# A change to a kernel

A Trainium2 kernel in raw Bass. Each change is traced through the code before it is run; then its result is given, and at the end why.

## The inputs

The reference program's inputs, by name, type and shape:

~~~text
x: float32 [8, 256, 256]
ctx_1024: float32 [8, 256, 256]
g_xattn: float32 [1]
g_ffn: float32 [1]
L0_xattn_Wq: float32 [256, 256]
L0_xattn_Wk: float32 [256, 256]
L0_xattn_Wv: float32 [256, 256]
L0_ffn_Wg: float32 [8, 256]
L0_ffn_W1: float32 [8, 512, 256]
L0_ffn_b1: float32 [8, 512]
L0_ffn_A1: float32 [8, 16, 256]
L0_ffn_B1: float32 [8, 512, 16]
L0_ffn_W2: float32 [8, 256, 512]
L0_ffn_b2: float32 [8, 256]
L0_ffn_A2: float32 [8, 16, 512]
L0_ffn_B2: float32 [8, 256, 16]
L0_ffn_W3: float32 [8, 512, 256]
L0_ffn_b3: float32 [8, 512]
L0_ffn_A3: float32 [8, 16, 256]
L0_ffn_B3: float32 [8, 512, 16]
~~~

## The kernel

This version passes the check below. Parts that the changes do not touch are left out, as marked.

~~~python
from contextlib import ExitStack
import numpy as np
import concourse.bass as bass
from concourse import mybir
F32 = mybir.dt.float32
F32R = mybir.dt.float32r
BF16 = mybir.dt.bfloat16
I32 = mybir.dt.int32
U32 = mybir.dt.uint32
ALU = mybir.AluOpType
ACT = mybir.ActivationFunctionType
AX = mybir.AxisListType.X
P = 128
B, S, D = 8, 256, 256
E, HID, R, K = 8, 512, 16, 2
TOK = B * S
NJ = TOK // P
CH = D // P
HC = HID // P
TPB = S // P
NT_SLOTS = TOK * K // P + E - 1
XBUF = 4
KJ = K * NJ
EPS = 1e-5
GAMMA = 0.96875
KINDS = 3
WCOL = CH * HID
UNITS = 2 * KINDS
UC = WCOL // 2
LCOL = D + HID
LROWS = 3 * R
EARLY = 2
NSTAGE = 6
BCOL = 2 * HID + D
C_TRI, C_IOTA, C_SEG = 0, P, 2 * P
C_HI = 3 * P
C_TILE = C_HI + KJ
C_E = C_TILE + NT_SLOTS
C_P = C_E + E
C_PAD = C_P + 1
C_END = C_PAD + 1
def flamingo(nc, x, ctxT, wqkv, tables, mask, gates_in, w_all, lora, biases, wgT, ident_in, consts, out):
    xn2_d = nc.dram_tensor("xn2_rows", (TOK, D + K), F32, kind="Internal").ap()
    out_rows = out.rearrange("b s d -> (b s) d")
    lora_d = nc.dram_tensor("lora_parts", (E, LROWS, KINDS * LCOL), F32, kind="Internal").ap()
    lora_rows = lora_d.rearrange("e (r a) c -> (e r) a c", a=3)
    whole = ExitStack()
    with whole:
        def sb(stack, name, shape, dt=F32):
            return stack.enter_context(nc.sbuf_tensor(name, shape, dt))
        def sem(name):
            return whole.enter_context(nc.semaphore(name))
        bank = [whole.enter_context(nc.psum_tensor(f"bank{i}", [P, 512], F32)) for i in range(8)]
        WH = sb(whole, "WH", [P, E * KINDS * WCOL], F32R)
        WL = sb(whole, "WL", [P, E * KINDS * WCOL], BF16)
        ident = sb(whole, "ident", [P, P])
        cst = sb(whole, "cst", [P, C_END])
# ... lines 58 to 80 left out
        LS = [sb(early, f"LS{i}", [LROWS, LCOL], F32R) for i in range(2)]
# ... lines 82 to 89 left out
        I8 = sb(early, "I8", [P, TPB, 8], U32)
        early.close()
        BB = sb(whole, "BB", [P, E, BCOL])
        gate = sb(whole, "gate", [P, NJ, K])
        gidx = sb(whole, "gidx", [P, NT_SLOTS], U32)
        sidx = sb(whole, "sidx", [P, NT_SLOTS], U32)
        is1 = sb(whole, "is1", [P, NT_SLOTS]); is0 = sb(whole, "is0", [P, NT_SLOTS])
        eid = sb(whole, "eid", [1, NT_SLOTS], I32)
        route = ExitStack()
        tri = sb(route, "tri", [P, P], BF16); ones = sb(route, "ones", [P, P], BF16)
        idxf = sb(route, "idxf", [P, K, NJ])
        OH = sb(route, "OH", [P, K, E, NJ], BF16); H = sb(route, "H", [P, E, NJ], BF16)
        CNT = sb(route, "CNT", [P, E, NJ]); INC = sb(route, "INC", [P, E, NJ])
        ti = sb(route, "ti", [P, E], I32); ts = sb(route, "ts", [P, E], I32)
        nt = sb(route, "nt", [P, E]); tend = sb(route, "tend", [P, E]); base = sb(route, "base", [P, E])
        one8 = sb(route, "one8", [P, E])
        Z = sb(route, "Z", [P, E, NJ]); PO = sb(route, "PO", [P, E, NJ])
        PK = sb(route, "PK", [P, K, E, NJ]); pos = sb(route, "pos", [P, K, NJ])
        posi = sb(route, "posi", [P, KJ], I32); sli = sb(route, "sli", [P, KJ], I32)
        tli = sb(route, "tli", [P, KJ], I32)
        slf = sb(route, "slf", [P, KJ]); tlf = sb(route, "tlf", [P, KJ])
        AT = sb(route, "AT", [P, KJ, 3, NT_SLOTS], BF16)
        BS = [sb(route, f"BS{i}", [P, KJ // 4, P], BF16) for i in range(2)]
        SV = sb(route, "SV", [P, 3, NT_SLOTS]); val = sb(route, "val", [P, NT_SLOTS])
        gof = sb(route, "gof", [P, NT_SLOTS]); nh = sb(route, "nh", [P, NT_SLOTS])
        ET = sb(route, "ET", [1, NT_SLOTS, E]); ef = sb(route, "ef", [1, NT_SLOTS])
        dl = sb(route, "dl", [P, NJ]); e2 = sb(route, "e2", [P, NJ]); den = sb(route, "den", [P, NJ])
        wa = sb(route, "wa", [P, NJ]); wb = sb(route, "wb", [P, NJ])
        route.close()
        tiles = ExitStack()
        xg = [sb(tiles, f"xg{q}", [P, D + K]) for q in range(XBUF)]
        xh = [sb(tiles, f"xh{p}", [P, D], F32R) for p in range(2)]
        xl = [sb(tiles, f"xl{p}", [P, D], F32R) for p in range(2)]
        xb = [sb(tiles, f"xb{p}", [P, D], BF16) for p in range(2)]
        h1 = sb(tiles, "h1", [P, HID])
# ... lines 125 to 131 left out
        s_waited = sem("s_waited")
        s_ktab, s_vtab, s_tab, s_gin, s_cst = sem("s_ktab"), sem("s_vtab"), sem("s_tab"), sem("s_gin"), sem("s_cst")
        s_xload, s_ctx = [sem(f"s_xload{p}") for p in range(2)], [sem(f"s_ctx{p}") for p in range(2)]
        s_stage = [sem(f"s_stage{i}") for i in range(NSTAGE)]
# ... lines 136 to 146 left out
        s_mv2, s_sd2, s_nm2, s_xn2, s_xn2Tp, s_xn2T = (sem("s_mv2"), sem("s_sd2"), sem("s_nm2"), sem("s_xn2"), sem("s_xn2Tp"),
                                                 sem("s_xn2T"))
        s_logit, s_L = sem("s_logit"), sem("s_L")
        s_ln = sem("s_ln")
        s_top, s_two = sem("s_top"), sem("s_two")
        s_r = sem("s_r")
        s_bb = sem("s_bb")
        s_h1b, s_h3b, s_b2g = sem("s_h1b"), sem("s_h3b"), sem("s_b2g")
        s_H, s_rank, s_slots = sem("s_H"), sem("s_rank"), sem("s_slots")
        s_ind, s_bs, s_atj, s_atp = sem("s_ind"), sem("s_bs"), sem("s_atj"), sem("s_atp")
        s_routed, s_e2, s_dl = sem("s_routed"), sem("s_e2"), sem("s_dl")
        s_gates, s_gates_d, s_g0, s_gs = sem("s_gates"), sem("s_gates_d"), sem("s_g0"), sem("s_gs")
        s_xg = [sem(f"s_xg{q}") for q in range(XBUF)]
        s_xT, s_xh, s_xl, s_xb = sem("s_xT"), sem("s_xh"), sem("s_xl"), sem("s_xb")
        s_h1, s_h3, s_silu, s_g = sem("s_h1"), sem("s_h3"), sem("s_silu"), sem("s_g")
        s_gT, s_gh, s_gl, s_gb = sem("s_gT"), sem("s_gh"), sem("s_gl"), sem("s_gb")
        s_y, s_ys = sem("s_y"), sem("s_ys")
        s_scat = [sem(f"s_scat{p}") for p in range(2)]
        block = whole.enter_context(nc.Block())
        pK, pQ, pV, pT, pS, pO = bank[:6]
        pW = bank[6:8]
        pL = pS[:, 3 * P:3 * P + TPB * E]
        def batch_steps(engine, step):
            for s in (0, 1):
                step(s, s % 2, True, s >= 1, False)
            with engine.Fori(1, B // 2) as r:
                for u in range(2):
                    step(2 * r + u, u, True, True, True)
            step(B, 0, False, True, True)
            step(B + 1, 1, False, False, True)
        def tile_steps(engine, step):
            for i in range(NT_SLOTS):
                step(i, i % XBUF, i == 0, i + 1 < NT_SLOTS)
        def half(s, u):
            return (s - u) // 2
        def pos_wait(eng, sm, val):
            if not isinstance(val, int) or val > 0:
                eng.wait_ge(sm, val)
        def settle(eng):
            eng.sem_inc(s_waited, 1)
# ... lines 187 to 193 left out
        def _(sp):
            def load_x(t, u):
                pos_wait(sp, s_x2, t - 1)
                settle(sp)
                sp.dma_start(xs[u][:], x[t]).then_inc(s_xload[u], 16)
            def load_ctx(t, u):
                pos_wait(sp, s_vproj, t - 1)
                settle(sp)
                sp.dma_start(cx[u][:], ctxT[t]).then_inc(s_ctx[u], 16)
# ... lines 203 to 226 left out
            def turn(t, u, more=True, units=True):
                if units:
                    load_units(t - 2, u, 0)
                if more:
                    load_ctx(t, u)
                if units:
                    load_units(t - 2, u, 1)
                    load_units(t - 2, u, 2)
                if more:
                    load_x(t, u)
# ... lines 237 to 245 left out
            turn(B + 1, 1, more=False)
            sp.dma_start(cst[:], consts).then_inc(s_cst, 16)
            sp.wait_ge(s_store, 32 * B)
            sp.wait_ge(s_wl, E * UNITS)
            sp.wait_ge(s_L, B)
            for e in range(E):
                sp.dma_start(BB[:, e, :], biases[e:e + 1, :].to_broadcast([P, BCOL])).then_inc(s_bb, 16)
                if e == 0:
                    sp.wait_ge(s_gates, 1)
# ... lines 255 to 259 left out
        def _(pe):
            pe.wait_ge(s_ktab, 2 * 16)
            def unit(s, u, m):
# ... lines 263 to 267 left out
                L = LS[lb]
# ... lines 269 to 277 left out
            def transposes(src, sig):
                for t in range(TPB):
                    for c in range(CH):
                        last = nc.tensor.transpose(pT[:, c * S + t * P:c * S + (t + 1) * P], src[:, t, c * P:(c + 1) * P],
                                                   ident[:])
                last.then_inc(sig, 1)
            def step(s, u, one, two, three):
                def units(*ms):
                    if two:
                        for m in ms:
                            unit(s - 1, 1 - u, m)
# ... lines 289 to 339 left out
                if one:
                    pos_wait(pe, s_v, s)
                    for t in range(TPB):
                        for c in range(CH):
                            last = nc.tensor.matmul(pV[:, t * D:(t + 1) * D], cx[u][:, c, t * P:(t + 1) * P], wq[:, 2, c, :],
                                                    start=(c == 0), stop=(c == CH - 1))
                    last.then_inc(s_vproj, 1)
                if one:
# ... lines 348 to 351 left out
                    for m in range(2):
                        for c in range(CH):
                            last = nc.tensor.matmul(pQ[:, m * S:(m + 1) * S], wq[:, 0, c, m * P:(m + 1) * P], xnT[:, c, :],
                                                    start=(c == 0), stop=(c == CH - 1))
                    last.then_inc(s_qproj, 1)
                if not final:
                    units(4, 5)
            batch_steps(pe, step)
            Hf = H[:].rearrange("p e j -> p (e j)")
            pe.wait_ge(s_H, 1)
            nc.tensor.matmul(pK[:, 0:P], tri[:], Hf, start=True, stop=True)
            nc.tensor.matmul(pQ[:, 0:P], ones[:], Hf, start=True, stop=True).then_inc(s_rank, 1)
            q = KJ // 4
            for kj in range(KJ):
                if kj % q == 0:
                    pe.wait_ge(s_bs, kj // q + 1)
                    pe.wait_ge(s_atj, kj // q + 1)
                    pe.wait_ge(s_atp, kj // q + 1)
                last = nc.tensor.matmul(pV[:, 0:3 * NT_SLOTS], BS[kj // q % 2][:, kj % q, :],
                                        AT[:, kj].rearrange("p a i -> p (a i)"), start=(kj == 0), stop=(kj == KJ - 1))
                if kj % q == q - 1:
                    last.then_inc(s_slots, 1)
            pX, pH1, pH3, pG, pY = bank[0], bank[1], bank[2], bank[3], bank[4]
            def x_transposes(i, q):
                pe.wait_ge(s_xg[q], 16 * ((i - q) // XBUF + 1))
                if i > 0:
                    pe.wait_ge(s_xh, i)
                    pe.wait_ge(s_xb, i)
                    pe.wait_ge(s_xl, i)
                for c in range(CH):
                    last = nc.tensor.transpose(pX[:, c * P:(c + 1) * P], xg[q][:, c * P:(c + 1) * P], ident[:])
                last.then_inc(s_xT, 1)
            def up(dst, i, p, e, kind, sig):
                pos_wait(pe, s_h1b if kind == 0 else s_h3b, i)
                for part, (lhs, W, ready) in enumerate(((xh, WH, s_xh), (xl, WH, s_xl), (xb, WL, s_xb))):
                    if kind == 0:
                        pe.wait_ge(ready, i + 1)
                    for c in range(CH):
                        last = nc.tensor.matmul(dst[:, :], lhs[p][:, c * P:(c + 1) * P],
                                                W[:, bass.ds(e * (UNITS * UC) + (2 * kind + c) * UC, HID)],
                                                start=(part == 0 and c == 0), stop=(part == 2 and c == CH - 1))
                last.then_inc(sig, 1)
            def g_transposes(i):
                pe.wait_ge(s_g, i + 1)
                for c in range(HC):
                    last = nc.tensor.transpose(pG[:, c * P:(c + 1) * P], g[:, c * P:(c + 1) * P], ident[:])
                last.then_inc(s_gT, 1)
            def down(i, e):
                pos_wait(pe, s_ys, i)
                for part, (lhs, W, ready) in enumerate(((gh, WH, s_gh), (gl, WH, s_gl), (gb, WL, s_gb))):
                    pe.wait_ge(ready, i + 1)
                    for c in range(HC):
                        last = nc.tensor.matmul(pY[:, 0:D], lhs[:, c * P:(c + 1) * P],
                                                W[:, bass.ds(e * (UNITS * UC) + 4 * UC + c * D, D)],
                                                start=(part == 0 and c == 0), stop=(part == 2 and c == HC - 1))
                last.then_inc(s_y, 1)
            regs = [pe.alloc_register(f"expert{q}") for q in range(XBUF)]
            def expert(q):
                return pe.snap(regs[q], min_val=0, max_val=E - 1)
            def read_expert(i, q):
                pe.reg_load(regs[q], eid[0:1, i:i + 1])
            def tile(i, q, first, more):
                p = q % 2
                up(pH1, i, p, expert(q), 0, s_h1)
                if not first:
                    g_transposes(i - 1)
                if more:
                    x_transposes(i + 1, (q + 1) % XBUF)
                up(pH3, i, p, expert(q), 1, s_h3)
                if more:
                    read_expert(i + 1, (q + 1) % XBUF)
                if not first:
                    down(i - 1, expert((q - 1) % XBUF))
            pe.wait_ge(s_routed, 1)
            read_expert(0, 0)
            x_transposes(0, 0)
            tile_steps(pe, tile)
            g_transposes(NT_SLOTS - 1)
            down(NT_SLOTS - 1, expert((NT_SLOTS - 1) % XBUF))
        @block.scalar
        def _(act):
            act.dma_start(gin[:], gates_in).then_inc(s_gin, 16)
            act.wait_ge(s_gin, 16)
            nc.scalar.activation(tg[:], gin[:], ACT.Tanh).then_inc(s_tg, 1)
            act.wait_ge(s_eps, 1)
            def store_factors(part, e0, e1):
                act.dma_start(lora_rows[e0 * R:e1 * R, part, :], lpart[part][e0 * R:e1 * R, :].bitcast(F32)
                              ).then_inc(s_lstore[0 if e0 == 0 else 1], 16)
            def round_factors():
                act.wait_ge(s_lraw, 16)
                nc.scalar.activation(lpart[0], lraw, ACT.Copy).then_inc(s_lhi, 1)
                act.wait_ge(s_lhi, 1)
                store_factors(0, 0, EARLY)
            def pair_factors():
                for part, cols in ((1, lB), (2, lA)):
                    for a, b in cols:
                        last = nc.scalar.activation(lpart[part][:, a:b], lraw[:, a:b], ACT.Copy)
                    last.then_inc(s_lround, 1)
                for part in (1, 2):
                    act.wait_ge(s_lround, part)
                    act.wait_ge(s_lrest[part - 1], KINDS)
                    store_factors(part, 0, EARLY)
            def weight_hi(s, u, m):
                act.wait_ge(s_add, s * UNITS + m + 1)
                nc.scalar.activation(w_dst(WH, s, m), stage[(u * UNITS + m) % NSTAGE][:], ACT.Copy).then_inc(s_wh, 1)
            def normal(src, rs, nm, dst, sig):
                for t in range(TPB):
                    last = nc.scalar.activation(dst[:, t, :], src[:, t, :], ACT.Identity, scale=rs[:, t:t + 1],
                                                bias=nm[:, t:t + 1])
                last.then_inc(sig, 1)
            def step(s, u, one, two, three):
# ... lines 463 to 471 left out
                if three:
                    act.wait_ge(s_xn2Tp, s - 1)
                    nc.scalar.activation(xn2T[:].rearrange("p c t -> p (c t)"), pT[:, :], ACT.Copy).then_inc(s_xn2T, 1)
                    if not two:
                        for m in range(4, UNITS):
# ... lines 477 to 480 left out
                if one:
                    act.wait_ge(s_xnTp, s + 1)
                    nc.scalar.activation(xnT[:].rearrange("p c t -> p (c t)"), pT[:, :], ACT.Copy).then_inc(s_xnT, 1)
                if first:
                    pair_factors()
# ... lines 486 to 490 left out
                if one:
                    act.wait_ge(s_vproj, s + 1)
                    nc.scalar.activation(v[u][:].rearrange("p t d -> p (t d)"), pV[:, :], ACT.Copy).then_inc(s_v, 1)
                if two:
                    act.wait_ge(s_nm2, s)
                    normal(x2, rs2, nm2, xn2, s_xn2)
                if two:
# ... lines 498 to 505 left out
                        act.dma_start(rows_d[rows, 0:D].rearrange("(t p) d -> p t d", p=P), buf[:]).then_inc(s_store, 16)
                    for m in range(4, UNITS if one else 4):
                        weight_hi(s - 1, 1 - u, m)
                    if isinstance(s, int) and s == 1:
                        for part in range(3):
                            store_factors(part, EARLY, E)
            batch_steps(act, step)
            act.wait_ge(s_dl, 1)
            nc.scalar.activation(e2[:], dl[:], ACT.Exp).then_inc(s_e2, 1)
            q = KJ // 4
            for c in range(4):
                act.wait_ge(s_ind, c + 1)
                nc.scalar.activation(AT[:, c * q:(c + 1) * q, 1, :], AT[:, c * q:(c + 1) * q, 2, :], ACT.Copy,
                                     scale=cst[:, C_P:C_P + 1]).then_inc(s_atp, 1)
            pX, pH1, pG = bank[0], bank[1], bank[3]
            def x_parts(i, p):
                act.wait_ge(s_xT, i + 1)
                pos_wait(act, s_h3, i - 1)
                nc.scalar.activation(xh[p][:], pX[:, 0:D], ACT.Copy).then_inc(s_xh, 1)
                nc.scalar.activation(xb[p][:], pX[:, 0:D], ACT.Copy).then_inc(s_xb, 1)
            def g_high(i):
                act.wait_ge(s_gT, i + 1)
                pos_wait(act, s_y, i)
                nc.scalar.activation(gh[:], pG[:, :], ACT.Copy).then_inc(s_gh, 1)
            def g_short(i):
                act.wait_ge(s_gh, i + 1)
                nc.scalar.activation(gb[:], gh[:].bitcast(F32), ACT.Copy).then_inc(s_gb, 1)
            def tile(i, q, first, more):
                p = q % 2
# ... lines 535 to 540 left out
                act.wait_ge(s_h1b, i + 1)
                nc.scalar.activation(h1[:], h1[:], ACT.Silu).then_inc(s_silu, 1)
                e = act.value_load(eid[0:1, i:i + 1], min_val=0, max_val=E - 1)
                act.wait_ge(s_gs, i + 1)
                if i >= 2:
                    act.wait_ge(s_scat[p], 16 * half(i, p))
                nc.scalar.activation(ys[p][:], BB[:, bass.ds(e, 1), 2 * HID:BCOL].rearrange("p o d -> p (o d)"), ACT.Copy,
                                     scale=gs[q]).then_inc(s_b2g, 1)
            act.wait_ge(s_routed, 1)
            act.wait_ge(s_bb, 16 * E)
            x_parts(0, 0)
            tile_steps(act, tile)
            g_high(NT_SLOTS - 1)
            g_short(NT_SLOTS - 1)
        @block.gpsimd
        def _(pool):
            def weight_lo(s, u, m):
                pool.wait_ge(s_wh, s * UNITS + m + 1)
                nc.gpsimd.tensor_tensor(w_dst(WL, s, m), stage[(u * UNITS + m) % NSTAGE][:], w_dst(WH, s, m).bitcast(F32),
                                        ALU.subtract).then_inc(s_wl, 1)
            def rotated(dst, sig):
                nc.gpsimd.tensor_tensor(dst[:, 0, :], tA[:, 0, :], tB[:, 1, :], ALU.subtract).then_inc(sig, 1)
                nc.gpsimd.tensor_tensor(dst[:, 1, :], tA[:, 1, :], tB[:, 0, :], ALU.add).then_inc(sig, 1)
            nc.gpsimd.memset(eps_t[:], EPS).then_inc(s_eps, 1)
            pool.wait_ge(s_lhi, 1)
            for a, b in lB[1:]:
                nc.gpsimd.tensor_tensor(lpart[2][:, a:b], lraw[:, a:b], lpart[0][:, a:b].bitcast(F32), ALU.subtract
                                        ).then_inc(s_lrest[1], 1)
            def step(s, u, one, two, three):
                if one:
                    pool.wait_ge(s_krot, s + 1)
                    if two:
                        pool.wait_ge(s_scores, s)
                    rotated(kT, s_kT)
                if two:
                    for m in range(4):
                        weight_lo(s - 1, 1 - u, m)
                if one:
                    pool.wait_ge(s_qrot, s + 1)
                    rotated(qT, s_qT)
                if two:
                    for m in range(4, UNITS):
                        weight_lo(s - 1, 1 - u, m)
            batch_steps(pool, step)
            pool.wait_ge(s_store, 32 * B)
            q = KJ // 4
            for c in range(4):
                pool.wait_ge(s_ind, c + 1)
                nc.gpsimd.tensor_tensor(AT[:, c * q:(c + 1) * q, 0, :], AT[:, c * q:(c + 1) * q, 2, :],
                                        cst[:, C_HI + c * q:C_HI + (c + 1) * q].unsqueeze(2).to_broadcast([P, q, NT_SLOTS]),
                                        ALU.mult).then_inc(s_atj, 1)
            def gather(i):
                q = i % XBUF
                if i >= XBUF:
                    pool.wait_ge(s_xT, i - XBUF + 1)
                    pool.wait_ge(s_gs, i - XBUF + 1)
                nc.gpsimd.indirect_dma_start(out=xg[q][:], out_offset=None, in_=xn2_d,
                                             in_offset=bass.IndirectOffsetOnAxis(ap=gidx[:, i:i + 1], axis=0)
                                             ).then_inc(s_xg[q], 16)
            def scatter(i):
                p = i % 2
                if i >= 1:
                    pool.wait_ge(s_scat[1 - p], 16 * ((i + p) // 2))
                pool.wait_ge(s_ys, i + 1)
                nc.gpsimd.indirect_dma_start(out=out_rows, out_offset=bass.IndirectOffsetOnAxis(ap=sidx[:, i:i + 1], axis=0),
                                             in_=ys[p][:], in_offset=None, bounds_check=TOK - 1,
                                             oob_is_err=False, compute_op=ALU.add).then_inc(s_scat[p], 16)
            pool.wait_ge(s_routed, 1)
            pool.wait_ge(s_gates_d, 16)
            for i in range(XBUF - 1):
                gather(i)
            for i in range(NT_SLOTS):
                if i + XBUF - 1 < NT_SLOTS:
                    gather(i + XBUF - 1)
                if i >= 1:
                    scatter(i - 1)
            scatter(NT_SLOTS - 1)
        @block.vector
        def _(dve):
            def add(s, u, m):
                n, b = s * UNITS + m, (u * UNITS + m) % NSTAGE
                dve.wait_ge(s_unit, n + 1)
                dve.wait_ge(s_stage[b], 16 * ((n - b) // NSTAGE + 1))
                nc.vector.tensor_tensor(stage[b][:], pW[m % 2][:, :], stage[b][:], ALU.add).then_inc(s_add, 1)
            def rotate(bankt, which, row, sig=None):
                dst = (tA, tB)[row]
                t = tab[:, which + row, :].unsqueeze(1).to_broadcast([P, 2, S])
                last = nc.vector.tensor_tensor(dst[:], bankt[:, :].rearrange("p (m t) -> p m t", m=2), t, ALU.mult)
                if sig is not None:
                    last.then_inc(sig, 1)
            def sums(src, st):
                for t in range(TPB):
                    last = nc.vector.bn_stats(st[:, t, :], src[:, t, :])
                last.then_inc(s_ln, 1)
            def variance(st, mv, sig, n):
                dve.wait_ge(s_ln, n + 1)
                settle(dve)
                for t in range(TPB):
                    last = nc.vector.bn_aggr(mv[:, t, :], st[:, t, :])
                last.then_inc(sig, 1)
            def scale(sd, rs):
                nc.vector.reciprocal(rs[:], sd[:]).then_inc(s_ln, 1)
            def shift(mv, rs, nm, sig, n):
                dve.wait_ge(s_ln, n + 2)
                nc.vector.scalar_tensor_tensor(nm[:], mv[:, :, 0], -1.0, rs[:], ALU.mult, ALU.mult).then_inc(sig, 1)
            dve.wait_ge(s_xload[0], 16)
            sums(xs[0], st1)
# ... lines 648 to 652 left out
            def factor_rests():
                dve.wait_ge(s_lhi, 1)
                for part, a, b in [(1, a, b) for a, b in lA] + [(2, *lB[0])]:
                    nc.vector.tensor_tensor(lpart[part][:, a:b], lraw[:, a:b], lpart[0][:, a:b].bitcast(F32), ALU.subtract
                                            ).then_inc(s_lrest[part - 1], 1)
            def step(s, u, one, two, three):
                first = isinstance(s, int) and s == 0
# ... lines 660 to 680 left out
                if two:
                    dve.wait_ge(s_scores, s)
                    pos_wait(dve, s_out, s - 1)
                    nc.vector.tensor_tensor(ret[:, 0:2 * P], pS[:, 0:2 * P], msk[:], ALU.mult)
                    nc.vector.tensor_tensor(ret[:, 2 * P:3 * P], pS[:, 2 * P:3 * P], msk[:, 0:P], ALU.mult).then_inc(s_ret, 1)
                    weight(0)
                    weight(1)
# ... lines 688 to 723 left out
                if three:
                    dve.wait_ge(s_top, 2 * b + 2)
                    nc.vector.tensor_copy(M2[:, bass.ds(b * TPB, TPB), :], M8[:, :, 0:K]).then_inc(s_two, 1)
                    nc.vector.tensor_copy(I2[:, bass.ds(b * TPB, TPB), :], I8[:, :, 0:K]).then_inc(s_two, 1)
                if one:
                    if first:
# ... lines 730 to 739 left out
            done = [0]
            def then(ins):
                done[0] += 1
                ins.then_inc(s_r, 1)
                dve.wait_ge(s_r, done[0])
            col = lambda c, n: cst[:, c:c + n]
            dve.wait_ge(s_two, 2 * B)
            dve.wait_ge(s_wl, E * UNITS)
            dve.wait_ge(s_store, 32 * B)
            dve.wait_ge(s_cst, 16)
            nc.vector.tensor_tensor(dl[:], M2[:, :, 1], M2[:, :, 0], ALU.subtract).then_inc(s_dl, 1)
            nc.vector.tensor_copy(tri[:], col(C_TRI, P))
            nc.vector.memset(ones[:], 1.0)
            nc.vector.memset(one8[:], 1.0)
            then(nc.vector.tensor_copy(idxf[:], I2[:].rearrange("p j k -> p k j")))
            for k in range(K):
                last = nc.vector.tensor_tensor(OH[:, k], col(C_E, E).unsqueeze(2).to_broadcast([P, E, NJ]),
                                               idxf[:, k].unsqueeze(1).to_broadcast([P, E, NJ]), ALU.is_equal)
            then(last)
            nc.vector.tensor_tensor(H[:], OH[:, 0], OH[:, 1], ALU.add).then_inc(s_H, 1)
            dve.wait_ge(s_e2, 1)
            then(nc.vector.tensor_scalar(den[:], e2[:], 1.0, None, ALU.add))
            then(nc.vector.reciprocal(wa[:], den[:]))
            then(nc.vector.tensor_tensor(wb[:], e2[:], wa[:], ALU.mult))
            nc.vector.tensor_scalar(gate[:, :, 0], wa[:], tg[:, 1:2], None, ALU.mult)
            nc.vector.tensor_scalar(gate[:, :, 1], wb[:], tg[:, 1:2], None, ALU.mult).then_inc(s_gates, 1)
            dve.wait_ge(s_rank, 1)
            flat = lambda t: t[:].rearrange("p e j -> p (e j)")
            then(nc.vector.tensor_copy(flat(CNT), pQ[:, 0:P]))
            then(nc.vector.tensor_tensor_scan(flat(INC), col(C_SEG, P), flat(CNT), 0.0, ALU.mult, ALU.add))
            then(nc.vector.tensor_scalar(ti[:], INC[:, :, NJ - 1], float(P - 1), None, ALU.add))
            then(nc.vector.tensor_scalar(ts[:], ti[:], 7, None, ALU.arith_shift_right))
            then(nc.vector.tensor_copy(nt[:], ts[:]))
            then(nc.vector.tensor_tensor_scan(tend[:], one8[:], nt[:], 0.0, ALU.mult, ALU.add))
            nc.vector.tensor_tensor(base[:], tend[:], nt[:], ALU.subtract)
            then(nc.vector.tensor_tensor(Z[:], INC[:], CNT[:], ALU.subtract))
            then(nc.vector.scalar_tensor_tensor(PO[:], base[:].unsqueeze(2).to_broadcast([P, E, NJ]), float(P), Z[:],
                                                ALU.mult, ALU.add))
            then(nc.vector.tensor_tensor(flat(Z), pK[:, 0:P], flat(PO), ALU.add))
            for k in range(K):
                last = nc.vector.tensor_tensor(PK[:, k], OH[:, k], Z[:], ALU.mult)
            then(last)
            then(nc.vector.reduce_sum(pos[:], PK[:].rearrange("p k e j -> p k j e"), axis=AX))
            posf = pos[:].rearrange("p k j -> p (k j)")
            then(nc.vector.tensor_copy(posi[:], posf))
            nc.vector.tensor_scalar(sli[:], posi[:], P - 1, None, ALU.bitwise_and)
            then(nc.vector.tensor_scalar(tli[:], posi[:], 7, None, ALU.arith_shift_right))
            nc.vector.tensor_copy(slf[:], sli[:])
            then(nc.vector.tensor_copy(tlf[:], tli[:]))
            q = KJ // 4
            for c in range(4):
                r = slice(c * q, (c + 1) * q)
                nc.vector.tensor_tensor(AT[:, r, 2, :], col(C_TILE, NT_SLOTS).unsqueeze(1).to_broadcast([P, q, NT_SLOTS]),
                                        tlf[:, r].unsqueeze(2).to_broadcast([P, q, NT_SLOTS]), ALU.is_equal).then_inc(s_ind, 1)
                if c >= 2:
                    dve.wait_ge(s_slots, c - 1)
                nc.vector.tensor_tensor(BS[c % 2][:], col(C_IOTA, P).unsqueeze(1).to_broadcast([P, q, P]),
                                        slf[:, r].unsqueeze(2).to_broadcast([P, q, P]), ALU.is_equal).then_inc(s_bs, 1)
            then(nc.vector.tensor_tensor(ET[:], cst[0:1, C_TILE:C_TILE + NT_SLOTS].unsqueeze(2).to_broadcast([1, NT_SLOTS, E]),
                                         tend[0:1, :].unsqueeze(1).to_broadcast([1, NT_SLOTS, E]), ALU.is_ge))
            then(nc.vector.reduce_sum(ef[:], ET[:], axis=AX))
            then(nc.vector.tensor_scalar(eid[:], ef[:], float(E - 1), None, ALU.min))
            dve.wait_ge(s_slots, 4)
            then(nc.vector.tensor_copy(SV[:].rearrange("p a i -> p (a i)"), pV[:, 0:3 * NT_SLOTS]))
            nc.vector.tensor_scalar(nh[:], SV[:, 2, :], -1.0, 1.0, ALU.mult, ALU.add)
            then(nc.vector.scalar_tensor_tensor(val[:], SV[:, 0, :], float(P), SV[:, 1, :], ALU.mult, ALU.add))
            then(nc.vector.tensor_scalar(is1[:], val[:], float(TOK), None, ALU.is_ge))
            nc.vector.tensor_scalar(is0[:], is1[:], -1.0, 1.0, ALU.mult, ALU.add)
            then(nc.vector.scalar_tensor_tensor(gof[:], is1[:], -float(TOK), val[:], ALU.mult, ALU.add))
            nc.vector.tensor_copy(gidx[:], gof[:])
            nc.vector.scalar_tensor_tensor(sidx[:], nh[:], col(C_PAD, 1), gof[:], ALU.mult, ALU.add).then_inc(s_routed, 1)
            pX, pH1, pH3, pG, pY = bank[0], bank[1], bank[2], bank[3], bank[4]
            def gates_of(i, q):
                dve.wait_ge(s_xg[q], 16 * ((i - q) // XBUF + 1))
                pos_wait(dve, s_gs, i)
                nc.vector.tensor_tensor(g0, xg[q][:, D:D + 1], is0[:, i:i + 1], ALU.mult).then_inc(s_g0, 1)
                dve.wait_ge(s_g0, i + 1)
                nc.vector.scalar_tensor_tensor(gs[q], xg[q][:, D + 1:D + 2], is1[:, i:i + 1], g0,
                                               ALU.mult, ALU.add).then_inc(s_gs, 1)
            def x_rest(i, p):
                dve.wait_ge(s_xh, i + 1)
                dve.wait_ge(s_xb, i + 1)
                nc.vector.tensor_tensor(xl[p][:], pX[:, 0:D], xh[p][:].bitcast(F32), ALU.subtract).then_inc(s_xl, 1)
            def g_rest(i):
                dve.wait_ge(s_gh, i + 1)
                nc.vector.tensor_tensor(gl[:], pG[:, :], gh[:].bitcast(F32), ALU.subtract).then_inc(s_gl, 1)
            def biased(dst, src, i, e, kind, ready, sig):
                dve.wait_ge(ready, i + 1)
                b = BB[:, bass.ds(e, 1), kind * HID:(kind + 1) * HID].rearrange("p o h -> p (o h)")
                nc.vector.tensor_tensor(dst[:], src[:, :], b, ALU.add).then_inc(sig, 1)
            def product(i, e):
                biased(g, pH3, i, e, 1, s_h3, s_h3b)
                dve.wait_ge(s_silu, i + 1)
                dve.wait_ge(s_h3b, i + 1)
                nc.vector.tensor_tensor(g[:], g[:], h1[:], ALU.mult).then_inc(s_g, 1)
            def result(i, q):
                p = q % 2
                dve.wait_ge(s_y, i + 1)
                dve.wait_ge(s_b2g, i + 1)
                nc.vector.scalar_tensor_tensor(ys[p][:], pY[:, 0:D], gs[q], ys[p][:], ALU.mult, ALU.add).then_inc(s_ys, 1)
            def tile(i, q, first, more):
                p = q % 2
                e = dve.value_load(eid[0:1, i:i + 1], min_val=0, max_val=E - 1)
                if more:
                    gates_of(i + 1, (q + 1) % XBUF)
                pos_wait(dve, s_g, i)
                biased(h1, pH1, i, e, 0, s_h1, s_h1b)
                if not first:
                    g_rest(i - 1)
                if more:
                    x_rest(i + 1, 1 - p)
                product(i, e)
                if not first:
                    result(i - 1, (q - 1) % XBUF)
            dve.wait_ge(s_routed, 1)
            dve.wait_ge(s_bb, 16 * E)
            x_rest(0, 0)
            gates_of(0, 0)
            tile_steps(dve, tile)
            g_rest(NT_SLOTS - 1)
            result(NT_SLOTS - 1, (NT_SLOTS - 1) % XBUF)
def shape_tables():
    f = np.float32
    base = (np.arange(0, D, 2, dtype=f) + f(0.4 * D)) / f(1.4 * D)
    at = np.arange(S, dtype=f)
    scale = np.power(base[None, :], (at[:, None] / f(512.0))).astype(f)
    freqs = (f(1.0) / np.power(f(10000.0), np.arange(D // 2, dtype=f) / f(D // 2))).astype(f)
    angle = (at[:, None] * freqs[None, :]).astype(f)
    sin, cos = np.sin(angle).astype(f), np.cos(angle).astype(f)
    inv = f(1.0) / scale
    tabs = np.stack([cos * scale, sin * scale, cos * inv, sin * inv], 0)
    tabs = np.ascontiguousarray(tabs.transpose(2, 0, 1)).astype(f)
    u, v = np.arange(S, dtype=f)[None, :], np.arange(P, dtype=f)[:, None]
    first = np.where(u >= v, np.power(f(GAMMA), np.maximum(u - v, 0)), 0).astype(f)
    return tabs, first
def routing_constants():
    c = np.zeros((P, C_END), np.float32)
    p = np.arange(P)
    c[:, C_TRI:C_TRI + P] = p[:, None] < p[None, :]
    c[:, C_IOTA:C_IOTA + P] = p[None, :]
    c[:, C_SEG:C_SEG + P] = (p % NJ != 0)[None, :]
    c[:, C_HI:C_HI + KJ] = np.arange(KJ)[None, :]
    c[:, C_TILE:C_TILE + NT_SLOTS] = np.arange(NT_SLOTS)[None, :]
    c[:, C_E:C_E + E] = np.arange(E)[None, :]
    c[:, C_P] = p
    c[:, C_PAD] = TOK + p
    return c
def kernel(**inputs):
# ... lines 888 to 916 left out
    args = [nc.dram_tensor(k, v.shape, mybir.dt.from_np(v.dtype), kind="ExternalInput").ap() for k, v in arrays.items()]
    out = nc.dram_tensor("out", (B, S, D), F32, kind="ExternalOutput").ap()
# ... lines 919 to 922 left out
~~~

## The check

Each version is built for the chip and then run in the instruction-level simulator with its race detector on. The run must end, and the outputs must be finite and agree with the reference within bounds. A version can fail by a data race, a semaphore race, a deadlock, NaN or inf, wrong values, a read of memory that it has not written, or a refusal by the build. The simulator fills memory that was never written with NaN and refuses most reads of bytes that still belong to an earlier tile. The race detector takes semaphore waits and drains, with what follows from them, as order. Queue order serves between TensorE's matmuls and transposes, except in the row-tile case below; on another engine it does not order a compute instruction's write after an earlier compute instruction's read, whatever the distance. It also counts as data races, when nothing orders them, two engines on one PSUM bank and 32-partition quadrant, reads included; two matmuls from different row tiles of one tiling mode into one bank and quadrant; and two Pool instructions in which different Q7 cores both read or both write the same 16 partitions, the cores being counted from each operand's start partition. A wait on an engine's compute instruction covers its earlier compute instructions. Most reads of SBUF or PSUM bytes last written under another tensor's name are refused, padding included.

## Change 1, to the kernel above

~~~diff
--- before.py
+++ after.py
@@ -21,6 +21,7 @@
 NT_SLOTS = TOK * K // P + E - 1
 XBUF = 4
 KJ = K * NJ
+KQ = KJ // 4
 EPS = 1e-5
 GAMMA = 0.96875
 KINDS = 3
@@ -103,16 +104,19 @@
         ti = sb(route, "ti", [P, E], I32); ts = sb(route, "ts", [P, E], I32)
         nt = sb(route, "nt", [P, E]); tend = sb(route, "tend", [P, E]); base = sb(route, "base", [P, E])
         one8 = sb(route, "one8", [P, E])
-        Z = sb(route, "Z", [P, E, NJ]); PO = sb(route, "PO", [P, E, NJ])
-        PK = sb(route, "PK", [P, K, E, NJ]); pos = sb(route, "pos", [P, K, NJ])
+        Z = sb(route, "Z", [P, E, NJ])
+        PK = sb(route, "PK", [P, K, E, NJ]); PO = PK[:, 0]; pos = sb(route, "pos", [P, K, NJ])
         posi = sb(route, "posi", [P, KJ], I32); sli = sb(route, "sli", [P, KJ], I32)
         tli = sb(route, "tli", [P, KJ], I32)
-        slf = sb(route, "slf", [P, KJ]); tlf = sb(route, "tlf", [P, KJ])
-        AT = sb(route, "AT", [P, KJ, 3, NT_SLOTS], BF16)
-        BS = [sb(route, f"BS{i}", [P, KJ // 4, P], BF16) for i in range(2)]
+        slf = sb(route, "slf", [P, KJ], BF16); tlf = sb(route, "tlf", [P, KJ], BF16)
+        AT = sb(route, "AT", [P, 4, 3, NT_SLOTS, KQ], BF16)
+        BS = [sb(route, f"BS{i}", [P, P, KQ], BF16) for i in range(2)]
+        slots_x = sb(route, "slots_x", [P, P, KQ], BF16); tiles_x = sb(route, "tiles_x", [P, NT_SLOTS, KQ], BF16)
+        hi_x = sb(route, "hi_x", [P, KJ], BF16)
         SV = sb(route, "SV", [P, 3, NT_SLOTS]); val = sb(route, "val", [P, NT_SLOTS])
         gof = sb(route, "gof", [P, NT_SLOTS]); nh = sb(route, "nh", [P, NT_SLOTS])
-        ET = sb(route, "ET", [1, NT_SLOTS, E]); ef = sb(route, "ef", [1, NT_SLOTS])
+        ET = slots_x[0:1].rearrange("p s w -> p (s w)")[:, 0:2 * NT_SLOTS * E].bitcast(F32).rearrange("p (i e) -> p i e", e=E)
+        ef = sb(route, "ef", [1, NT_SLOTS])
         dl = sb(route, "dl", [P, NJ]); e2 = sb(route, "e2", [P, NJ]); den = sb(route, "den", [P, NJ])
         wa = sb(route, "wa", [P, NJ]); wb = sb(route, "wb", [P, NJ])
         route.close()
@@ -153,7 +157,8 @@
         s_bb = sem("s_bb")
         s_h1b, s_h3b, s_b2g = sem("s_h1b"), sem("s_h3b"), sem("s_b2g")
         s_H, s_rank, s_slots = sem("s_H"), sem("s_rank"), sem("s_slots")
-        s_ind, s_bs, s_atj, s_atp = sem("s_ind"), sem("s_bs"), sem("s_atj"), sem("s_atp")
+        s_ind, s_bs, s_atj, s_atp, s_grid = sem("s_ind"), sem("s_bs"), sem("s_atj"), sem("s_atp"), sem("s_grid")
+        s_rows, s_eid = sem("s_rows"), sem("s_eid")
         s_routed, s_e2, s_dl = sem("s_routed"), sem("s_e2"), sem("s_dl")
         s_gates, s_gates_d, s_g0, s_gs = sem("s_gates"), sem("s_gates_d"), sem("s_g0"), sem("s_gs")
         s_xg = [sem(f"s_xg{q}") for q in range(XBUF)]
@@ -361,15 +366,15 @@
             pe.wait_ge(s_H, 1)
             nc.tensor.matmul(pK[:, 0:P], tri[:], Hf, start=True, stop=True)
             nc.tensor.matmul(pQ[:, 0:P], ones[:], Hf, start=True, stop=True).then_inc(s_rank, 1)
-            q = KJ // 4
             for kj in range(KJ):
-                if kj % q == 0:
-                    pe.wait_ge(s_bs, kj // q + 1)
-                    pe.wait_ge(s_atj, kj // q + 1)
-                    pe.wait_ge(s_atp, kj // q + 1)
-                last = nc.tensor.matmul(pV[:, 0:3 * NT_SLOTS], BS[kj // q % 2][:, kj % q, :],
-                                        AT[:, kj].rearrange("p a i -> p (a i)"), start=(kj == 0), stop=(kj == KJ - 1))
-                if kj % q == q - 1:
+                c, w = kj // KQ, kj % KQ
+                if w == 0:
+                    pe.wait_ge(s_bs, c + 1)
+                    pe.wait_ge(s_atj, c + 1)
+                    pe.wait_ge(s_atp, c + 1)
+                last = nc.tensor.matmul(pV[:, 0:3 * NT_SLOTS], BS[c % 2][:, :, w],
+                                        AT[:, c].rearrange("p a i w -> p (a i) w")[:, :, w], start=(kj == 0), stop=(kj == KJ - 1))
+                if w == KQ - 1:
                     last.then_inc(s_slots, 1)
             pX, pH1, pH3, pG, pY = bank[0], bank[1], bank[2], bank[3], bank[4]
             def x_transposes(i, q):
@@ -422,7 +427,7 @@
                     read_expert(i + 1, (q + 1) % XBUF)
                 if not first:
                     down(i - 1, expert((q - 1) % XBUF))
-            pe.wait_ge(s_routed, 1)
+            pe.wait_ge(s_eid, 1)
             read_expert(0, 0)
             x_transposes(0, 0)
             tile_steps(pe, tile)
@@ -512,11 +517,9 @@
             batch_steps(act, step)
             act.wait_ge(s_dl, 1)
             nc.scalar.activation(e2[:], dl[:], ACT.Exp).then_inc(s_e2, 1)
-            q = KJ // 4
             for c in range(4):
                 act.wait_ge(s_ind, c + 1)
-                nc.scalar.activation(AT[:, c * q:(c + 1) * q, 1, :], AT[:, c * q:(c + 1) * q, 2, :], ACT.Copy,
-                                     scale=cst[:, C_P:C_P + 1]).then_inc(s_atp, 1)
+                nc.scalar.activation(AT[:, c, 1], AT[:, c, 2], ACT.Copy, scale=cst[:, C_P:C_P + 1]).then_inc(s_atp, 1)
             pX, pH1, pG = bank[0], bank[1], bank[3]
             def x_parts(i, p):
                 act.wait_ge(s_xT, i + 1)
@@ -547,6 +550,7 @@
                 nc.scalar.activation(ys[p][:], BB[:, bass.ds(e, 1), 2 * HID:BCOL].rearrange("p o d -> p (o d)"), ACT.Copy,
                                      scale=gs[q]).then_inc(s_b2g, 1)
             act.wait_ge(s_routed, 1)
+            act.wait_ge(s_eid, 1)
             act.wait_ge(s_bb, 16 * E)
             x_parts(0, 0)
             tile_steps(act, tile)
@@ -583,12 +587,11 @@
                         weight_lo(s - 1, 1 - u, m)
             batch_steps(pool, step)
             pool.wait_ge(s_store, 32 * B)
-            q = KJ // 4
-            for c in range(4):
-                pool.wait_ge(s_ind, c + 1)
-                nc.gpsimd.tensor_tensor(AT[:, c * q:(c + 1) * q, 0, :], AT[:, c * q:(c + 1) * q, 2, :],
-                                        cst[:, C_HI + c * q:C_HI + (c + 1) * q].unsqueeze(2).to_broadcast([P, q, NT_SLOTS]),
-                                        ALU.mult).then_inc(s_atj, 1)
+            pool.wait_ge(s_two, 2 * B)
+            pool.wait_ge(s_cst, 16)
+            nc.gpsimd.tensor_copy(tiles_x[:], cst[:, C_TILE:C_TILE + NT_SLOTS].unsqueeze(2).to_broadcast([P, NT_SLOTS, KQ]))
+            nc.gpsimd.tensor_copy(hi_x[:], cst[:, C_HI:C_HI + KJ])
+            nc.gpsimd.tensor_copy(slots_x[:], cst[:, C_IOTA:C_IOTA + P].unsqueeze(2).to_broadcast([P, P, KQ])).then_inc(s_grid, 1)
             def gather(i):
                 q = i % XBUF
                 if i >= XBUF:
@@ -605,10 +608,11 @@
                 nc.gpsimd.indirect_dma_start(out=out_rows, out_offset=bass.IndirectOffsetOnAxis(ap=sidx[:, i:i + 1], axis=0),
                                              in_=ys[p][:], in_offset=None, bounds_check=TOK - 1,
                                              oob_is_err=False, compute_op=ALU.add).then_inc(s_scat[p], 16)
-            pool.wait_ge(s_routed, 1)
+            pool.wait_ge(s_rows, 1)
             pool.wait_ge(s_gates_d, 16)
             for i in range(XBUF - 1):
                 gather(i)
+            pool.wait_ge(s_routed, 1)
             for i in range(NT_SLOTS):
                 if i + XBUF - 1 < NT_SLOTS:
                     gather(i + XBUF - 1)
@@ -773,9 +777,9 @@
             then(nc.vector.tensor_tensor_scan(tend[:], one8[:], nt[:], 0.0, ALU.mult, ALU.add))
             nc.vector.tensor_tensor(base[:], tend[:], nt[:], ALU.subtract)
             then(nc.vector.tensor_tensor(Z[:], INC[:], CNT[:], ALU.subtract))
-            then(nc.vector.scalar_tensor_tensor(PO[:], base[:].unsqueeze(2).to_broadcast([P, E, NJ]), float(P), Z[:],
+            then(nc.vector.scalar_tensor_tensor(PO, base[:].unsqueeze(2).to_broadcast([P, E, NJ]), float(P), Z[:],
                                                 ALU.mult, ALU.add))
-            then(nc.vector.tensor_tensor(flat(Z), pK[:, 0:P], flat(PO), ALU.add))
+            then(nc.vector.tensor_tensor(flat(Z), pK[:, 0:P], PO.rearrange("p e j -> p (e j)"), ALU.add))
             for k in range(K):
                 last = nc.vector.tensor_tensor(PK[:, k], OH[:, k], Z[:], ALU.mult)
             then(last)
@@ -786,27 +790,29 @@
             then(nc.vector.tensor_scalar(tli[:], posi[:], 7, None, ALU.arith_shift_right))
             nc.vector.tensor_copy(slf[:], sli[:])
             then(nc.vector.tensor_copy(tlf[:], tli[:]))
-            q = KJ // 4
+            dve.wait_ge(s_grid, 1)
+            part = lambda t, c, n: t[:, c * KQ:(c + 1) * KQ].unsqueeze(1).to_broadcast([P, n, KQ])
             for c in range(4):
-                r = slice(c * q, (c + 1) * q)
-                nc.vector.tensor_tensor(AT[:, r, 2, :], col(C_TILE, NT_SLOTS).unsqueeze(1).to_broadcast([P, q, NT_SLOTS]),
-                                        tlf[:, r].unsqueeze(2).to_broadcast([P, q, NT_SLOTS]), ALU.is_equal).then_inc(s_ind, 1)
+                nc.vector.tensor_tensor(AT[:, c, 2], tiles_x[:], part(tlf, c, NT_SLOTS), ALU.is_equal).then_inc(s_ind, 1)
+            for c in range(4):
+                dve.wait_ge(s_ind, c + 1)
+                nc.vector.tensor_tensor(AT[:, c, 0], AT[:, c, 2], part(hi_x, c, NT_SLOTS), ALU.mult).then_inc(s_atj, 1)
+            for c in range(4):
                 if c >= 2:
                     dve.wait_ge(s_slots, c - 1)
-                nc.vector.tensor_tensor(BS[c % 2][:], col(C_IOTA, P).unsqueeze(1).to_broadcast([P, q, P]),
-                                        slf[:, r].unsqueeze(2).to_broadcast([P, q, P]), ALU.is_equal).then_inc(s_bs, 1)
-            then(nc.vector.tensor_tensor(ET[:], cst[0:1, C_TILE:C_TILE + NT_SLOTS].unsqueeze(2).to_broadcast([1, NT_SLOTS, E]),
-                                         tend[0:1, :].unsqueeze(1).to_broadcast([1, NT_SLOTS, E]), ALU.is_ge))
-            then(nc.vector.reduce_sum(ef[:], ET[:], axis=AX))
-            then(nc.vector.tensor_scalar(eid[:], ef[:], float(E - 1), None, ALU.min))
+                nc.vector.tensor_tensor(BS[c % 2][:], slots_x[:], part(slf, c, P), ALU.is_equal).then_inc(s_bs, 1)
             dve.wait_ge(s_slots, 4)
             then(nc.vector.tensor_copy(SV[:].rearrange("p a i -> p (a i)"), pV[:, 0:3 * NT_SLOTS]))
             nc.vector.tensor_scalar(nh[:], SV[:, 2, :], -1.0, 1.0, ALU.mult, ALU.add)
             then(nc.vector.scalar_tensor_tensor(val[:], SV[:, 0, :], float(P), SV[:, 1, :], ALU.mult, ALU.add))
             then(nc.vector.tensor_scalar(is1[:], val[:], float(TOK), None, ALU.is_ge))
+            then(nc.vector.scalar_tensor_tensor(gof[:], is1[:], -float(TOK), val[:], ALU.mult, ALU.add))
+            nc.vector.tensor_copy(gidx[:], gof[:]).then_inc(s_rows, 1)
+            then(nc.vector.tensor_tensor(ET, cst[0:1, C_TILE:C_TILE + NT_SLOTS].unsqueeze(2).to_broadcast([1, NT_SLOTS, E]),
+                                         tend[0:1, :].unsqueeze(1).to_broadcast([1, NT_SLOTS, E]), ALU.is_ge))
+            then(nc.vector.reduce_sum(ef[:], ET, axis=AX))
+            nc.vector.tensor_scalar(eid[:], ef[:], float(E - 1), None, ALU.min).then_inc(s_eid, 1)
             nc.vector.tensor_scalar(is0[:], is1[:], -1.0, 1.0, ALU.mult, ALU.add)
-            then(nc.vector.scalar_tensor_tensor(gof[:], is1[:], -float(TOK), val[:], ALU.mult, ALU.add))
-            nc.vector.tensor_copy(gidx[:], gof[:])
             nc.vector.scalar_tensor_tensor(sidx[:], nh[:], col(C_PAD, 1), gof[:], ALU.mult, ALU.add).then_inc(s_routed, 1)
             pX, pH1, pH3, pG, pY = bank[0], bank[1], bank[2], bank[3], bank[4]
             def gates_of(i, q):
@@ -852,6 +858,7 @@
                 if not first:
                     result(i - 1, (q - 1) % XBUF)
             dve.wait_ge(s_routed, 1)
+            dve.wait_ge(s_eid, 1)
             dve.wait_ge(s_bb, 16 * E)
             x_rest(0, 0)
             gates_of(0, 0)
~~~

### Trace

1. The diff, in order.
   - `KQ = KJ // 4` is 32 // 4 = 8.
   - `PO` becomes the view `PK[:, 0]`. `slf` and `tlf` become BF16. `AT` becomes [P,4,3,39,8] and each `BS` [P,128,8]. `slots_x`, `tiles_x` and `hi_x` are new, and `ET` becomes a view of `slots_x`.
   - New semaphores: `s_grid`, `s_rows`, `s_eid`.
   - PE: strided slot operands, and `s_eid` in place of `s_routed`.
   - ACT: whole-chunk `AT` products and one more wait.
   - Pool: the `AT` multiplies give way to three copies. The first gathers wait on `s_rows`, and `s_routed` moves after them.
   - DVE: new loops, the row-0 `AT` product, and `ET`/`eid` moved after `gidx`. One more wait before the tiles.

2. Constants. `NT_SLOTS` = 4096/128 + 7 = 39. `AT` holds 4·3·39·8·2 = 7488 bytes, as before; each `BS` holds 2048, as before. `slots_x` adds 2048, `tiles_x` 624 and `hi_x` 64. `ET` (1248), `PO` (512) and 128 bytes of `slf`/`tlf` go. The growth is 848 bytes, and the total cannot be formed because lines are left out.

3. Is `PO` overwritten too early? The write of `PO` ends in `then`, and so does `flat(Z) = pK + PO`, so the read has finished before `PK[:, k]` is written. The alias is ordered.

4. Are the slot products right? For chunk c and lane w, the stationary operand is `BS[c % 2][:, :, w]`, 128 columns of step 8. The moving one is `AT[:, c]` flattened to 117 columns of step 8. The output is `pV[:, 0:117]`, in `a i` order as `SV` expects. At kj=0, (c,w)=(0,0); at kj=17, (2,1); at kj=31, (3,7). `s_slots` rises at 7, 15, 23 and 31. The partition dimension is untouched, and the values (0 to 127, 0 to 38, hi up to 31) are exact in BF16.

5. Do the waits cover those operands? `s_ind` rises 1 to 4 from row 2. DVE waits c+1 and writes row 0 with `s_atj`; ACT waits c+1 and writes row 1 with `s_atp`. PE waits for `s_bs`, `s_atj` and `s_atp` at c+1. `BS[0]` at c=2 is rewritten after `s_slots` ≥ 1 and `BS[1]` at c=3 after 2. `then(tlf)` covers `slf` too, and `s_grid`, on the last Pool copy, covers `tiles_x` and `hi_x`. These close.

6. May `ET` overwrite `slots_x`? The last reader is the `BS` instruction at c=3, which raises `s_bs` to 4. PE waits for that before `s_slots` reaches 4, and DVE waits `s_slots` ≥ 4 before `ET`. The view takes 624 of 1024 BF16 elements, or 312 F32, on partition 0, and is read under the same name. Ordered.

7. The three new Pool copies. They follow `pool.wait_ge(s_store, 32 * B)`, `s_two` ≥ 16 and `s_cst`. The old first Pool write into route memory waited on `s_ind`, which DVE raised after `dve.wait_ge(s_wl, E * UNITS)`. Pool itself no longer waits for its last `weight_lo`, which reads `stage[...]`. Is `stage` in memory that the copies reuse? The lines that allocate it (58 to 80) are left out, so this stays a possible write after read on Pool and not a finding. The Trainium skill's GPSIMD page says consecutive Pool instructions are no barrier between the Q7 cores, so queue position would not settle it in general.

8. The moved gathers. Pool now does `pool.wait_ge(s_rows, 1)`, `pool.wait_ge(s_gates_d, 16)`, then `gather(0)`, `gather(1)`, `gather(2)`, and only then `pool.wait_ge(s_routed, 1)`. `gidx` carries the `s_rows` increment, so the indices are ready. What lies under `xg`? `route.close()` comes before `tiles` is allocated, so `xg` starts where the route tensors started.

9. Route offsets in bytes per partition: `tri` 0–256, `ones` to 512, `idxf` to 640, `OH` to 1152, `H` to 1408, `CNT` to 1920, `INC` to 2432, `ti` to 2464, `ts` to 2496, `nt` to 2528, `tend` 2528–2560, `base` to 2592, `one8` to 2624, `Z` to 3136, `PK` to 4160. Each `xg` is (256+2)·4 = 1032 bytes: `xg[0]` 0–1032, `xg[1]` 1032–2064, `xg[2]` 2064–3096, or 2112–3144 with 32-byte padding. `tend` lies inside `xg[2]` either way.

10. Is `tend` still live then? DVE order after the change is `gidx ... .then_inc(s_rows, 1)`, then `ET` from `tend[0:1, :]`, then `ef`, then `eid` with `s_eid`. So the read of `tend` comes after the increment that releases the gathers. A wait on `s_rows` covers `gidx` and earlier instructions, not `ET`. `s_gates_d` belongs to the gate rows, whose SP side waits on `s_gates`, raised long before `ET`. `s_routed`, which would cover `ET`, is waited for after `gather(2)`. Nothing printed orders the `xg[2]` DMA write after the `tend` read. At i=0 and i=1 the gathers miss `tend`; i=2 hits it on all partitions, partition 0 included.

11. Other route reads after `s_rows`: `nh` and `gof` for `sidx`, and `slots_x` under `ET`. They lie after `AT` and both `BS`, beyond byte 16000, clear of the first three `xg`. `is1`, `is0`, `eid` and `cst` are in `whole`. Only `tend` collides.

12. The remaining waits. PE starts at `s_eid`, which covers the DVE reads of `pK`, `pQ` and `pV` before it reuses banks 0 to 4. ACT and DVE wait for both `s_routed` and `s_eid` before they write tile buffers. Each of these semaphores has one increment and no cycle forms, so no hang appears.

13. Weighing. The certain fault is the unordered pair of `gather(2)` writing `xg[2]` over `tend` and DVE reading `tend` for `ET`. It exists on every schedule, since it rests on missing order rather than timing. The read is likely to win in time, and a refused read of another tile's bytes is the less likely report. The Pool copies over a possible `stage` are second, and of the same class. The forecast is a data race on `tend`.

Verdict before the run: it fails with a data race (chance of passing: 6 in 100).

### Result

The version failed with a data race.

~~~text
RaceCondition: Single-core race (core 0)
WRITE(xg2) without proper synchronization with prior op READ(tend) which is DVE instruction #310, but this WRITE is only synchronized with DVE instructions through #309. The current op is SDMA packets on SWDGE queue 0 (qPoolDynamic) engines 0,1,2,3,4,5,6,7,8,9,10,11,12,13,14,15 (#2 on engine 0).
Prior Instruction I-8609 : DVE TensorTensor out=[dt.float32@slots_x_set:[[512, 1], [1, 312]]] in=[dt.float32@cst_set+416:[[465, 1], [1, 39], [0, 8]], dt.float32@tend_set:[[8, 1], [0, 39], [1, 8]]] op=AluOpType.is_ge  update:S[s_r]++1
Current Instruction I-7747 :  PL DMACopy out=[dt.float32@xg2_set:[[258, 128], [1, 258]]] in=[dt.float32@xn2_rows_set:[[258, 2048], [1, 258]], dt.uint32@gidx_set+2:[[39, 128], [1, 1]], R[Pool_last_index_7745]] queue=qPoolDynamic mode=Copy oob_is_err=True cce_op=AluOpType.bypass single_packet=False ant_dge_precooked=False  update:S[s_xg2]+=16
~~~

## Trying a fix

Step 10 found it: the unsynchronised WRITE(xg2) is `gather(2)`. DVE instruction #310 is the `ET` read of `tend`, and `s_rows` covers only #309, the `gidx` copy. The repair can put that read before the increment. Moving the `ET` instruction alone suffices; the gathers stay early.

~~~diff
--- before.py
+++ after.py
@@ -808,7 +808,7 @@
             then(nc.vector.tensor_scalar(is1[:], val[:], float(TOK), None, ALU.is_ge))
             then(nc.vector.scalar_tensor_tensor(gof[:], is1[:], -float(TOK), val[:], ALU.mult, ALU.add))
-            nc.vector.tensor_copy(gidx[:], gof[:]).then_inc(s_rows, 1)
             then(nc.vector.tensor_tensor(ET, cst[0:1, C_TILE:C_TILE + NT_SLOTS].unsqueeze(2).to_broadcast([1, NT_SLOTS, E]),
                                          tend[0:1, :].unsqueeze(1).to_broadcast([1, NT_SLOTS, E]), ALU.is_ge))
+            nc.vector.tensor_copy(gidx[:], gof[:]).then_inc(s_rows, 1)
             then(nc.vector.reduce_sum(ef[:], ET, axis=AX))
             nc.vector.tensor_scalar(eid[:], ef[:], float(E - 1), None, ALU.min).then_inc(s_eid, 1)
~~~

`ET` now finishes before `gidx` raises `s_rows`, so all three early gathers follow the last read of `tend`. `ET` still follows `s_slots` ≥ 4, and `ef` reads it from `slots_x`, far above `xg[2]`. The `s_r` count and the space total stay the same. What remains is a fault that the stopped run had not reached, in the tile phase or in the values; the printed waits there close, so a pass is likely. Chance of passing: 90 in 100.

The patched version passed the check.

The pass confirms that the race on `tend` is gone in the simulator; it was not run on a chip. The patch cures the fault: `gidx` now follows the finished `ET`. "`s_rows` covers only #309" is too narrow: it covers the earlier DVE instructions too, "through #309". The first gathers give up their overlap with `ET`. Allocating `tend` beyond the first three `xg` buffers is another place to mend.

## Why change 1 failed

The rule, from the check, is that a write into reused SBUF must be ordered after an engine's earlier read by semaphore waits or drains, or by what follows from them; a wait on an engine's compute instruction covers its earlier compute instructions, not the next. Before the change every gather waited for `s_routed`, raised after `ET`.

A run on the chip could go wrong too: the Trainium skill's overview calls unsynchronised access to one memory a real hazard, and a late read would give wrong expert numbers. How often that happens is not run; DMA latency makes the read likely to win.

The trace in hindsight. Steps 8 to 10 decided it, and they hold. Step 9 gave `xg[2]` both without gaps and with 32-byte padding; `tend` lies inside it either way, and the reported race bears the overlap out. Step 11's list of later route reads leaves out the read of `ef` for `eid`; `ef` is allocated after `slots_x`, so it too is clear of the first three `xg`. Step 7 left open, because the `stage` allocation is left out, whether the Pool copies reuse its memory. The patched version keeps those copies and every allocation as they were, so its pass settles that doubt for the simulator only. Step 13's view that the read likely wins is not run on a chip.

To carry over. When a DMA into reused SBUF is released by an earlier semaphore, compare the bytes it writes with every old tensor that any engine may still read or write after that increment.
